# Adaptive layernorm attention followed by token-routed light and heavy attention

A Trainium2 kernel in raw Bass, and a series of changes to it. Each change is traced through the code, then its result is given.

Each engine runs its own program, built by `run_slots`, which walks `END` = 158 slots and issues every listed stage whose phase and lag match the slot. Phase A computes the first attention and layernorm for 16 batches, T stages choose tokens by 50 coordinate-descent iterations, phase L applies the light attention, and phase H gathers 128 routed tokens per batch, attends from them over the batch's 256 tokens and scatters the products back with an add. PE writes eight PSUM banks, the Scalar and Vector engines evacuate them, Pool does normalisation, residual adds and indirect DMAs, and SP stores rows. Buffers are mostly doubled by batch parity. Only semaphore counts in the dictionaries `a`, `r`, `lt` and `hv`, plus a few startup semaphores, order one engine after another.

## The inputs

The reference program's inputs, by name, type and shape:

~~~text
L0_attn_x: float32 [16, 256, 128]
L0_attn_W: float32 [128, 384]
L0_attn_b: float32 [384]
L0_ffn_gamma_light: float32 [128]
L0_ffn_wq_light: float32 [128, 512]
L0_ffn_wkv_light: float32 [128, 1024]
L0_ffn_wo_light: float32 [512, 128]
L0_ffn_q_routing_token: float32 [128]
L0_ffn_kv_routing_token: float32 [128]
L0_ffn_gamma_heavy: float32 [128]
L0_ffn_wq_heavy: float32 [128, 512]
L0_ffn_wkv_heavy: float32 [1024, 128]
L0_ffn_wo_heavy: float32 [512, 128]
L0_c: float32 [16, 128]
L0_wmod: float32 [128, 768]
~~~

## The kernel

This version passes the check below. Parts that the changes do not touch are left out, as marked.

~~~python
from contextlib import ExitStack
import numpy as np
import concourse.bass as bass
from concourse import mybir
from concourse.alu_op_type import AluOpType as ALU
ACT = mybir.ActivationFunctionType
AX = mybir.AxisListType
F32 = mybir.dt.float32
F32R = mybir.dt.float32r
U32 = mybir.dt.uint32
P = 128
B, N, D = 16, 256, 128
C = N // P
HEADS, DH = 8, 64
HID = HEADS * DH
NQ = 128
K_Q, K_KV = NQ * 9 / 8, float(N)
CD_ITERS = 50
LN_EPS = 1e-5
MASKED = -9.0e15
ATTN_SCALE = float(D) ** -0.5
HEAD_SCALE = float(DH) ** -0.5
PAIRS = B // 2
def at_least(eng, sem, value):
    if isinstance(value, int) and value <= 0:
        return
    eng.wait_ge(sem, value)
A_AT = [5 * b // 2 for b in range(B)]
SCORES_AT = A_AT[-1] + 12
H0 = SCORES_AT + 29
L0 = H0 - 4 * B
END = H0 + 4 * B + 16
def run_slots(stages):
    for t in range(END):
        for phase, lag, f, *unit in stages:
            if phase == "A":
                if t - lag in A_AT:
                    f(A_AT.index(t - lag))
            elif phase == "T":
                f(t)
            else:
                b, rest = divmod(t - lag - (L0 if phase == "L" else H0), 4)
                if rest == 0 and 0 <= b < B:
                    f(b, *unit)
def adaln_routed_attention(nc, x, w_attn, b_attn, gamma_l, wq_l, wkv_l, wo_l, q_tok, kv_tok,
                           gamma_h, wq_h, wkv_h, wo_h, c, wmod, out):
    with ExitStack() as ctx:
        def sb(name, shape, dt=F32):
            return ctx.enter_context(nc.sbuf_tensor(name, shape, dt))
        def sem(name):
            return ctx.enter_context(nc.semaphore(name))
        ps = [ctx.enter_context(nc.psum_tensor(f"bank{i}", [P, 512], F32)) for i in range(8)]
        xh_dram = nc.dram_tensor("xh_scratch", [B * N, D], F32).ap()
        mod_rows_dram = nc.dram_tensor("mod_rows_scratch", [B, 4, D], F32).ap()
        out_rows = out.rearrange("b n d -> (b n) d")
        X = sb("X", [P, B, C, D])
# ... lines 57 to 82 left out
        R = 2 * B
# ... lines 84 to 120 left out
        QT = [sb(f"QT{i}", [P, 4, N]) for i in two]
        KT = [sb(f"KT{i}", [P, 4, N]) for i in two]
        V = [sb(f"V{i}", [P, C, HID]) for i in two]
# ... lines 124 to 129 left out
        sb = lambda name, shape, dt=F32: early.enter_context(nc.sbuf_tensor(name, shape, dt))
# ... lines 131 to 166 left out
        xg = [sb(f"xg{i}", [NQ, D]) for i in two]
        xq = [sb(f"xq{i}", [P, NQ]) for i in two]
        rt = [sb(f"rt{i}", [NQ, D]) for i in two]
        x_in = [sem(f"x_in{i}") for i in range(4)]
# ... lines 171 to 182 left out
        a = {n: sem("a_" + n) for n in (
            "xl", "hp", "hT", "qkp", "vp", "qkT", "v", "Sp", "sm", "nmx", "p", "PTp", "PT", "Op", "ri",
            "ao", "x1", "st", "mv", "ve", "rs", "nm", "hn", "hm", "h2", "ss", "ssc", "rn", "s4", "S", "xh",
            "xhd0", "xhd1", "xp", "xhi", "xlo")}
        r = {n: sem("r_" + n) for n in (
            "Sd", "Sp", "rows", "smax", "c", "t", "e", "u", "ln", "na", "sc", "top", "at", "left", "w1", "w", "t1", "selp",
            "selT")}
        lt = {n: sem("l_" + n) for n in (
            "qkp", "vp", "qka", "qkd", "va", "vd", "Sp", "mx", "p", "ri", "pn", "PTp", "PT", "Op", "oTa", "oTd", "outp",
            "fin", "x", "st")}
        hv = {n: sem("h_" + n) for n in (
            "xg0", "xg1", "xqp", "xq", "qp", "q", "kp", "ka", "kd", "vp", "v", "Sp", "mx", "p", "ri", "pn",
            "PTp", "PT", "Op", "oT", "outp", "fin", "out0", "out1")}
        block = ctx.enter_context(nc.Block())
        MOD_FIRST = 4
        ROUNDS = NQ // 8
        HEAVY_PIECES = (4, 6)
        ACT_PT = SCORES_AT - L0 - 6
        SCORE_BANKS = ((0, 7), (2, 3))
        VALUE_BANKS = (6, 4)
        U_FIRST = float(np.float32(np.exp(40.0)))
        SEGMENTS = (0, 17, 33, CD_ITERS - 1)
        ITERATIONS_AT = {SCORES_AT + at: (n, n + count) for at, n, count in (
            (3, 0, 6), (4, 6, 6), (5, 12, 5), (8, 17, 6), (9, 23, 6), (10, 29, 4), (13, 33, 6), (14, 39, 6), (15, 45, 4))}
        LN_AT = [SCORES_AT + at for at in (6, 11, 16)]
        TOP_AT = SCORES_AT + 18
        PACK_AT = TOP_AT + ROUNDS // 2
        A_LAGS = {"s": 4, "x": 13, "h": 2, "qk": 3, "o": 7, "p": 5, "v": 4}
        A_BANKS = {"x": 5, "h": 5, "s": 1, "o": 1, "p": 5, "qk": 1, "v": 5}
        FILL_BANKS = {"x": 6, "h": 5, "s": 2, "o": 3, "p": 4, "qk": 1, "v": 5}
        def a_bank(use, b):
            return (FILL_BANKS if A_AT[b] + A_LAGS[use] < L0 else A_BANKS)[use]
        def evacuation(use, b):
            name, per_batch = {"x": ("xlo", 1), "h": ("hT", 1), "p": ("PT", 1), "v": ("v", 1),
                               "s": ("sm", 2), "o": ("ao", 2), "qk": ("qkT", 2)}[use]
            return a[name], per_batch * (b + 1)
        def emptied(use, b):
            order = sorted((A_AT[i] + lag, n, u, i) for i in range(B) for n, (u, lag) in enumerate(A_LAGS.items())
                           if a_bank(u, i) == a_bank(use, b))
            n = [(u, i) for _, _, u, i in order].index((use, b))
            return evacuation(*order[n - 1][2:]) if n else (None, 0)
        def filled(use):
            last = [b for b in range(B) if A_AT[b] + A_LAGS[use] < L0]
            return evacuation(use, last[-1]) if last else (None, 0)
        @block.sync
        def _(sp):
            for i in range(4):
                sp.dma_start(X[:, 4 * i:4 * i + 4, :, :],
                             x[4 * i:4 * i + 4].rearrange("b (c p) d -> p b c d", p=P)).then_inc(x_in[i], 16)
                if i == 0:
                    sp.dma_start(w_at[:, :], w_attn).then_inc(w_at_in, 16)
            sp.dma_start(wq_raw[:, 0, :], wq_l).then_inc(wl_in, 16)
            sp.dma_start(wkv_raw[:, :], wkv_l).then_inc(wl_in, 16)
            for dst, src in ((bv_bc[:, :], b_attn[2 * D:3 * D]), (tok_bc[:, 0, :], q_tok), (tok_bc[:, 1, :], kv_tok)):
                sp.dma_start(dst, src.rearrange("(a d) -> a d", a=1).broadcast_to([P, D])).then_inc(bc_in, 16)
            sp.wait_ge(fix_done, 3)
            sp.dma_start(mod_rows_dram, mod_fix[:, :, :]).then_inc(mod_out, 16)
            sp.wait_ge(mod_out, 16)
            for i, (lo, hi) in enumerate(((0, MOD_FIRST), (MOD_FIRST, B))):
                sp.dma_start(mod_bc[:, lo:hi].rearrange("p b j d -> p (b j d)"),
                             mod_rows_dram[lo:hi].rearrange("b j d -> (b j d)").rearrange("(a n) -> a n", a=1)
                             .broadcast_to([P, (hi - lo) * 4 * D])).then_inc(mod_in[i], 16)
            def keep_rows(b):
                sp.wait_ge(a["xh"], b + 1)
                sp.dma_start(xh_dram[b * N:(b + 1) * N].rearrange("(c p) d -> p c d", p=P), xhs[b % 2][:, :, :])\
                    .then_inc(a[f"xhd{b % 2}"], 16)
            def store_light(b):
                sp.wait_ge(lt["x"], b + 1)
                sp.dma_start(out[b].rearrange("(c p) d -> p c d", p=P), X[:, b]).then_inc(lt["st"], 16)
            run_slots([("A", 13, keep_rows), ("L", 12, store_light)])
            sp.wait_ge(lt["st"], 16 * B)
            for k in range(2):
                sp.wait_ge(hv[f"out{k}"], 16 * PAIRS)
        @block.gpsimd
        def _(pool):
            pool.memset(ident[:, :], 0.0).then_inc(g_const, 1)
            pool.memset(mask[:, :], 0.0).then_inc(g_const, 1)
            pool.memset(neg_half[:, :], -0.5).then_inc(g_const, 1)
# ... lines 261 to 274 left out
            def rstd1(n, lo, hi):
                pool.wait_ge(ve1_done, n + 1)
                pool.tensor_tensor(rs1[:, lo:hi], ve1[:, lo:hi], neg_half[:, lo:hi], ALU.pow).then_inc(rs1_done, 1)
# ... lines 278 to 287 left out
            def residual(b):
                pool.wait_ge(a["ao"], 2 * b + 2)
                pool.tensor_tensor(X[:, b], X[:, b], ao[b % 2][:, :, :], ALU.add).then_inc(a["x1"], 1)
            def ln2_rstd(b):
                pool.wait_ge(a["ve"], b + 1)
                at_least(pool, a["hn"], 2 * (b - 1))
                pool.tensor_tensor(rs2[b % 2][:, :], ve2[b % 2][:, :], neg_half[:, 0:C], ALU.pow).then_inc(a["rs"], 1)
# ... lines 295 to 307 left out
            def rms(b):
                pool.wait_ge(a["ssc"], b + 1)
                at_least(pool, a["xh"], b - 1)
                pool.tensor_tensor(rn[b % 2][:, :], ssc[b % 2][:, :], neg_half[:, 0:C], ALU.pow).then_inc(a["rn"], 1)
            def xhat(b):
# ... lines 313 to 316 left out
                pool.tensor_tensor(xhs[k][:, :, :], h2[k][:, :, :], rn[k][:, :, None].broadcast_to([P, C, D]), ALU.mult)\
                    .then_inc(a["xh"], 1)
            def normalise(b, u):
                g = 4 * b + u
                pool.wait_ge(lt["ri"], g + 1)
                q = pr[u][:, :].rearrange("p (h t) -> p h t", h=4)
                pool.tensor_tensor(q, q, rinv[u][:, :, None].broadcast_to([P, 4, P]), ALU.mult)\
                    .then_inc(lt["pn"], 1)
            def add_light(b):
                pool.wait_ge(lt["fin"], b + 1)
                pool.tensor_tensor(X[:, b], X[:, b], tmp[b % 2][:, :, :], ALU.add).then_inc(lt["x"], 1)
            def normalise_h(b, u):
                g = 4 * b + u
                pool.wait_ge(hv["ri"], g + 1)
                q = pr[u][:, :].rearrange("p (h t) -> p h t", h=2)
                pool.tensor_tensor(q, q, rinv[u][:, 0:2, None].broadcast_to([P, 2, N]), ALU.mult)\
                    .then_inc(hv["pn"], 1)
            def gather_rows(b):
                at_least(pool, hv["xqp"], b - 1)
                pool.indirect_dma_start(xg[b % 2][:, :], None, xh_dram, bass.IndirectOffsetOnAxis(rows_at[:, b:b + 1], 0))\
                    .then_inc(hv[f"xg{b % 2}"], 16)
            def gather_first(t):
                if t == H0 - 1:
# ... lines 340 to 342 left out
                    gather_rows(0)
            def gather(b):
                if b + 1 < B:
                    gather_rows(b + 1)
            def scatter(b):
                pool.wait_ge(hv["fin"], b + 1)
                if b == 0:
                    pool.wait_ge(lt["st"], 16 * B)
                pool.indirect_dma_start(out_rows, bass.IndirectOffsetOnAxis(rows_at[:, b:b + 1], 0), rt[b % 2][:, :], None,
                                        compute_op=ALU.add).then_inc(hv[f"out{b % 2}"], 16)
            run_slots([("L", 5, normalise, 1), ("A", 12, xhat), ("L", 13, add_light), ("A", 8, ln2_rstd),
                       ("T", 0, gather_first), ("H", 9, normalise_h, 3), ("L", 4, normalise, 0), ("A", 11, rms),
                       ("A", 7, residual), ("H", 6, normalise_h, 0), ("H", 6, normalise_h, 1), ("H", 6, normalise_h, 2),
                       ("H", 1, gather), ("L", 6, normalise, 3), ("H", 19, scatter), ("L", 5, normalise, 2),
                       ("A", 9, modulate)])
        @block.scalar
        def _(act):
            act.preload_act_table_set("natural_log_exp_and_others")
            act.dma_start(c_sb[:, :], c).then_inc(c_in, 16)
            act.dma_start(wmod_sb[:, :], wmod).then_inc(wmod_in, 16)
            for j in range(2):
                act.dma_start(b_col[:, j:j + 1], b_attn[j * D:(j + 1) * D].rearrange("(p a) -> p a", a=1)).then_inc(col_in, 16)
            act.wait_ge(c_in, 16)
# ... lines 366 to 371 left out
            def ln1(b):
                k = b % 2
                act.wait_ge(nm1_done, 1 if b < 4 else 2)
                at_least(act, a["hp"], b - 1)
                for i in range(C):
                    act.activation(xl[k][:, i, :], X[:, b, i, :], ACT.Identity, bias=nm1_bc[:, b, i:i + 1],
                                   scale=rs1_bc[:, b, i:i + 1]).then_inc(a["xl"], 1)
            def h_evac(b):
                act.wait_ge(a["hp"], b + 1)
                at_least(act, a["vp"], b - 1)
                act.activation(hT[b % 2][:, :], ps[a_bank("h", b)][:, 0:N], ACT.Identity, bias=modT[:, 0, b:b + 1],
                               scale=modT[:, 1, b:b + 1]).then_inc(a["hT"], 1)
# ... lines 384 to 409 left out
            def pt_evac_a(b):
                act.wait_ge(a["PTp"], b + 1)
                at_least(act, a["Op"], b - 1)
                act.activation(pta[b % 2][:, :], ps[a_bank("p", b)][:, 0:3 * P], ACT.Copy).then_inc(a["PT"], 1)
            def squares(b):
                k = b % 2
# ... lines 416 to 421 left out
            def xt_hi(b):
                act.wait_ge(a["xp"], b + 1)
                act.activation(XT_hi[:, b, :], ps[a_bank("x", b)][:, 0:N], ACT.Copy).then_inc(a["xhi"], 1)
# ... lines 425 to 436 left out
            def project_evac(b, j):
                act.wait_ge(lt["qkp"], 4 * b + 2 * j + 1)
                at_least(act, lt["Sp"], 2 * (b - 1))
                act.activation((QT, KT)[j][b % 2][:, 0:2, :], ps[0][:, :].rearrange("p (c t) -> p c t", c=2), ACT.Copy)\
                    .then_inc(lt["qka"], 1)
            def q_evac_l(b):
                project_evac(b, 0)
            def k_evac_l(b):
                project_evac(b, 1)
            def v_evac_l(b):
                act.wait_ge(lt["vp"], 2 * b + 1)
                at_least(act, lt["Op"], 2 * (b - 2) + 1)
                act.activation(V[b % 2][:, 0, :], ps[0][:, :], ACT.Copy).then_inc(lt["va"], 1)
            def o_evac(b):
                act.wait_ge(lt["Op"], 2 * b + 1)
                at_least(act, lt["outp"], b)
                act.activation(oT[0][:, :, :], ps[6][:, :].rearrange("p (q t) -> p q t", q=4), ACT.Copy)\
                    .then_inc(lt["oTa"], 1)
            def exps(b, u):
# ... lines 456 to 459 left out
                for i in range(4):
                    act.activation(pr[u][:, i * P:(i + 1) * P], ps[bank][:, i * P:(i + 1) * P], ACT.Exp,
                                   bias=nmx[u][:, i:i + 1],
                                   accum_out=sums[u][:, i:i + 1]).then_inc(lt["p"], 1)
            def pt_evac_act(b, u):
                g = 4 * b + u
                if g < ACT_PT:
                    return
                act.wait_ge(lt["PTp"], g + 1)
                at_least(act, lt["Op"], g // 2 - 1)
                act.wait_ge(lt["PT"], g)
                act.activation(pt[u][:, :], ps[4][:, :], ACT.Copy).then_inc(lt["PT"], 1)
            def xq_evac(b):
                act.wait_ge(hv["xqp"], b + 1)
                act.activation(xq[b % 2][:, :], ps[1][:, 0:NQ], ACT.Copy).then_inc(hv["xq"], 1)
            def k_evac_h(b):
                act.wait_ge(hv["kp"], 2 * b + 1)
                if b < 2:
# ... lines 478 to 488 left out
            def exps_h(b, u):
                g = 4 * b + u
                act.wait_ge(hv["mx"], g + 1)
                if g < 4:
                    act.wait_ge(lt["PTp"], 4 * B - 3 + g)
                at_least(act, hv["PTp"], g - 3)
                bank = SCORE_BANKS[u // 2][u % 2]
                for i in range(2):
                    act.activation(pr[u][:, i * N:(i + 1) * N], ps[bank][:, i * N:(i + 1) * N], ACT.Exp,
                                   bias=nmx[u][:, i:i + 1],
                                   accum_out=sums[u][:, i:i + 1]).then_inc(hv["p"], 1)
            def pt_evac_h(b, u):
                g = 4 * b + u
                act.wait_ge(hv["PTp"], g + 1)
                if g == 0:
                    act.wait_ge(lt["Op"], 2 * B)
                at_least(act, hv["Op"], b)
                act.activation(pt[u][:, :], ps[4][:, :], ACT.Copy).then_inc(hv["PT"], 1)
            run_slots([("A", 6, pt_evac_a), ("H", 8, pt_evac_h, 3), ("H", 3, k_evac_h), ("L", 7, pt_evac_act, 2),
                       ("A", 5, exps_a), ("T", 0, cd_act), ("H", 6, exps_h, 3), ("L", 6, pt_evac_act, 1),
                       ("A", 2, h_evac), ("L", 5, exps, 2), ("L", 3, k_evac_l), ("H", 5, exps_h, 1), ("L", 2, q_evac_l),
                       ("L", 4, exps, 0), ("H", 6, pt_evac_h, 0), ("A", 13, xt_hi), ("H", 5, exps_h, 2),
                       ("A", 3, qk_evac), ("H", 1, xq_evac), ("L", 7, pt_evac_act, 3), ("L", 4, exps, 1),
                       ("L", 6, exps, 3), ("A", 10, squares), ("L", 5, pt_evac_act, 0), ("A", 1, ln1),
                       ("H", 2, q_evac_h), ("L", 9, o_evac), ("H", 7, pt_evac_h, 2), ("H", 4, exps_h, 0), ("A", 9, ln2),
                       ("H", 6, pt_evac_h, 1), ("L", 4, v_evac_l)])
        @block.tensor
        def _(pe):
            def triple(out, weights, moving, start=True, stop=True):
                pe.matmul(out, weights[1], moving[0], start=start, stop=False)
                pe.matmul(out, weights[0], moving[1], start=False, stop=False)
                return pe.matmul(out, weights[0], moving[0], start=False, stop=stop)
            def keep_busy(n):
                for _ in range(n):
                    pe.transpose(ps[0][:, 0:P], ident[:, :], ident[:, :])
            pe.wait_ge(g_tab, 1)
            keep_busy(15)
            pe.wait_ge(c_act, 1)
            pe.transpose(ps[4][:, 0:B], c_s[:, :], ident[0:B, 0:B]).then_inc(cT_ps, 1)
            keep_busy(6)
            pe.wait_ge(cT_sb, 1)
            pe.wait_ge(wmod_in, 16)
            for j in range(2):
                mm = pe.matmul(ps[7][:, j * B:(j + 1) * B], wmod_sb[:, j * D:(j + 1) * D], cT[:, :],
                               start=True, stop=True)
            mm.then_inc(col_ps, 1)
            pe.matmul(ps[6][0:B, :], cT[:, :], wmod_sb[:, 2 * D:6 * D], start=True, stop=True).then_inc(row_ps, 1)
            pe.wait_ge(w_at_in, 16)
            def heavy_piece(t):
                if t not in HEAVY_PIECES:
                    return
                n = HEAVY_PIECES.index(t)
                if n == 0:
                    pe.wait_ge(col_sb, 2)
                    pe.wait_ge(wh_in, 80)
                else:
                    pe.wait_ge(w_split, 4)
                for q in range(4):
                    mm = pe.transpose(ps[7][:, q * P:(q + 1) * P], (wk_hT, wv_hT)[n][:, q, :], ident[:, :])
                mm.then_inc(w_ps, 1)
            def h_transpose(b):
                if b == 0:
                    keep_busy(8)
                pe.wait_ge(a["xl"], 2 * b + 2)
                at_least(pe, *emptied("h", b))
                for i in range(C):
                    mm = pe.transpose(ps[a_bank("h", b)][:, i * P:(i + 1) * P], xl[b % 2][:, i, :], ident[:, :])
                mm.then_inc(a["hp"], 1)
            def query_key(b):
                if b == 0:
                    keep_busy(5)
                pe.wait_ge(a["hT"], b + 1)
                at_least(pe, *emptied("qk", b))
                pe.matmul(ps[a_bank("qk", b)][:, 0:N], w_at[:, 0:D], hT[b % 2][:, :], start=True, stop=True)
                pe.matmul(ps[a_bank("qk", b)][:, N:2 * N], w_at[:, D:2 * D], hT[b % 2][:, :], start=True, stop=True).then_inc(a["qkp"], 1)
            def value_a(b):
                at_least(pe, *emptied("v", b))
                for i in range(C):
                    mm = pe.matmul(ps[a_bank("v", b)][:, i * P:(i + 1) * P], hT[b % 2][:, i * P:(i + 1) * P], w_at[:, 2 * D:3 * D],
                                   start=True, stop=True)
                mm.then_inc(a["vp"], 1)
            def scores_a(b):
                k = b % 2
                if b == 0:
                    keep_busy(12)
                pe.wait_ge(a["qkT"], 2 * b + 2)
                at_least(pe, *emptied("s", b))
                pe.matmul(ps[a_bank("s", b)][:, 0:P], qT[k][:, 0:P], kT[k][:, 0:P], start=True, stop=True)
                pe.matmul(ps[a_bank("s", b)][:, P:3 * P], qT[k][:, P:2 * P], kT[k][:, :], start=True, stop=True).then_inc(a["Sp"], 1)
            def p_transpose_a(b):
                if b == 0:
                    keep_busy(20)
                pe.wait_ge(a["p"], 2 * b + 2)
                at_least(pe, *emptied("p", b))
                for i in range(3):
                    mm = pe.transpose(ps[a_bank("p", b)][:, i * P:(i + 1) * P], sm[b % 2][:, i * P:(i + 1) * P], ident[:, :])
                mm.then_inc(a["PTp"], 1)
            def values_a(b):
                k = b % 2
                pe.wait_ge(a["PT"], b + 1)
                pe.wait_ge(a["v"], b + 1)
                at_least(pe, *emptied("o", b))
                pe.matmul(ps[a_bank("o", b)][:, 0:P], pta[k][:, 0:P], va[k][:, 0, :], start=True, stop=True)
                pe.matmul(ps[a_bank("o", b)][:, P:2 * P], pta[k][:, P:2 * P], va[k][:, 0, :], start=True, stop=False)
                pe.matmul(ps[a_bank("o", b)][:, P:2 * P], pta[k][:, 2 * P:3 * P], va[k][:, 1, :], start=False, stop=True)\
                    .then_inc(a["Op"], 1)
            def x_transpose(b):
                pe.wait_ge(a["xh"], b + 1)
# ... lines 597 to 599 left out
                for i in range(C):
                    mm = pe.transpose(ps[a_bank("x", b)][:, i * P:(i + 1) * P], xhs[b % 2][:, i, :], ident[:, :])
                mm.then_inc(a["xp"], 1)
            def selection(t):
                if t == SCORES_AT + 1:
                    pe.wait_ge(r["Sd"], 2)
                    pe.wait_ge(a["ao"], 2 * B)
                    for i in range(C):
                        mm = pe.transpose(ps[1][0:R, i * P:(i + 1) * P], S_dense[:, i, :], ident[:, :])
                    mm.then_inc(r["Sp"], 1)
                if t == PACK_AT:
                    pe.wait_ge(r["w"], 3)
                    for i in range(4):
                        mm = pe.transpose(ps[1][:, i * R:(i + 1) * R], sel[:, i, :], ident[0:R, 0:R])
                    mm.then_inc(r["selp"], 1)
            def project_half(bank, weights, half, b):
                for i in range(2):
                    c = 2 * half + i
                    mm = triple(ps[bank][:, i * N:(i + 1) * N], [w[:, c * P:(c + 1) * P] for w in weights],
                                (XT_hi[:, b, :], XT_lo[:, b, :]))
                return mm
            def project_q_l(b):
                pe.wait_ge(a["xlo"], b + 1)
# ... lines 623 to 628 left out
            def project_k_l(b):
                pe.wait_ge(lt["qka"], 2 * b + 1)
                project_half(0, K_w, 0, b).then_inc(lt["qkp"], 1)
                pe.wait_ge(lt["qkd"], 2 * b + 1)
                project_half(7, K_w, 1, b).then_inc(lt["qkp"], 1)
            def project_v(b):
                for w in range(C):
                    pe.wait_ge(lt["p"], 16 * b + 4 * w + 4)
                    triple(ps[SCORE_BANKS[0][w]][:, :], [t[:, b, w * P:(w + 1) * P] for t in (XT_hi, XT_lo)],
                           [v[:, :] for v in V_w]).then_inc(lt["vp"], 1)
# ... lines 639 to 654 left out
            def p_transpose(b, u):
# ... lines 656 to 661 left out
                else:
                    pe.wait_ge(lt["PT"], g)
                for i in range(4):
                    mm = pe.transpose(ps[4][:, i * P:(i + 1) * P], pr[u][:, i * P:(i + 1) * P], ident[:, :])
                mm.then_inc(lt["PTp"], 1)
            def values(b):
                if b == 0:
# ... lines 669 to 672 left out
                for w in range(C):
                    pe.wait_ge(lt["PT"], 4 * b + 2 * w + 2)
                    if w == 1:
                        pe.wait_ge(lt["vd"], b + 1)
                    for q in range(4):
                        for i in range(2):
                            h = 2 * q + i
                            mm = pe.matmul(ps[VALUE_BANKS[w]][i * DH:(i + 1) * DH, q * P:(q + 1) * P],
                                           V[b % 2][:, w, h * DH:(h + 1) * DH],
                                           pt[2 * w + i][:, q * P:(q + 1) * P], start=True, stop=True)
                    mm.then_inc(lt["Op"], 1)
            def out_light(b):
                if b == 0:
                    pe.wait_ge(wo_in, 32)
                for w in range(C):
                    pe.wait_ge(lt[("oTa", "oTd")[w]], b + 1)
                    for q in range(4):
                        mm = pe.matmul(ps[6][:, w * D:(w + 1) * D], oT[w][:, q, :], wo_l_sb[:, q, :], start=(q == 0), stop=(q == 3))
                mm.then_inc(lt["outp"], 1)
            def row_transpose(b):
                pe.wait_ge(hv[f"xg{b % 2}"], 16 * (b // 2 + 1))
                if b == 0:
                    pe.wait_ge(r["selT"], 2)
                at_least(pe, hv["xq"], b)
                pe.transpose(ps[1][:, 0:NQ], xg[b % 2][:, :], ident[:, :]).then_inc(hv["xqp"], 1)
            def project_q(b):
                pe.wait_ge(hv["xq"], b + 1)
                if b == 0:
                    pe.wait_ge(lt["va"], B)
                    pe.wait_ge(w_scaled, 1)
                at_least(pe, hv["v"], 2 * b - 1)
                for c in range(4):
                    mm = pe.matmul(ps[0][:, c * NQ:(c + 1) * NQ], QH_w[:, c * P:(c + 1) * P], xq[b % 2][:, :],
                                   start=True, stop=True)
                mm.then_inc(hv["qp"], 1)
# ... lines 708 to 713 left out
            def project_kh_1(b):
                pe.wait_ge(hv["q"], b + 1)
                project_half(0, KH_w, 1, b).then_inc(hv["kp"], 1)
            def project_vh(b):
                for w in range(C):
                    pe.wait_ge(hv["p"], 8 * b + 2 * w + 2)
                    triple(ps[SCORE_BANKS[0][w]][:, :], [t[:, b, w * P:(w + 1) * P] for t in (XT_hi, XT_lo)],
                           [v[:, :] for v in VH_w]).then_inc(hv["vp"], 1)
# ... lines 722 to 732 left out
                            rows, c = slice(i * DH, (i + 1) * DH), 2 * n + m
                            mm = pe.matmul(ps[SCORE_BANKS[n][i]][:, m * N:(m + 1) * N], QT[b % 2][rows, c, 0:NQ],
                                           KT[b % 2][rows, c, :], start=True, stop=True)
                    mm.then_inc(hv["Sp"], 1)
            def p_transpose_h(b, u):
                g = 4 * b + u
                pe.wait_ge(hv["pn"], g + 1)
                if g == 0:
                    pe.wait_ge(lt["oTd"], B)
                at_least(pe, hv["PT"], g)
                for i in range(4):
                    mm = pe.transpose(ps[4][:, i * P:(i + 1) * P], pr[u][:, i * P:(i + 1) * P], ident[:, :])
                mm.then_inc(hv["PTp"], 1)
            def values_h(b):
                pe.wait_ge(hv["v"], 2 * b + 2)
                if b == 0:
                    pe.wait_ge(lt["fin"], B)
                at_least(pe, hv["oT"], b)
                for n in range(2):
                    pe.wait_ge(hv["PT"], 4 * b + 2 * n + 2)
                    for m in range(2):
                        for w in range(C):
                            for i in range(2):
                                c = 2 * n + m
                                h = 2 * c + i
                                mm = pe.matmul(ps[6][i * DH:(i + 1) * DH, c * NQ:(c + 1) * NQ],
                                               V[b % 2][:, w, h * DH:(h + 1) * DH],
                                               pt[2 * n + i][:, (2 * m + w) * P:(2 * m + w + 1) * P],
                                               start=(w == 0), stop=(w == C - 1))
                mm.then_inc(hv["Op"], 1)
            def out_heavy(b):
                pe.wait_ge(hv["oT"], b + 1)
                if b == 0:
                    pe.wait_ge(a["xlo"], B)
                at_least(pe, hv["fin"], b)
                for q in range(4):
                    mm = pe.matmul(ps[5][:, 0:D], oT[b % 2][:, q, :], wo_h_sb[:, q, :], start=(q == 0), stop=(q == 3))
                mm.then_inc(hv["outp"], 1)
            run_slots([("H", 12, out_heavy), ("L", 2, project_q_l), ("L", 9, values), ("L", 8, p_transpose, 3),
                       ("A", 6, p_transpose_a), ("L", 4, scores), ("H", 8, p_transpose_h, 3), ("A", 4, scores_a),
                       ("L", 5, project_v), ("T", 0, heavy_piece), ("H", 1, row_transpose), ("H", 7, p_transpose_h, 1),
# ... lines 774 to 779 left out
        def _(dve):
# ... lines 781 to 791 left out
            def stats1(i):
                dve.wait_ge(x_in[i], 16)
                for b in range(4 * i, 4 * i + 4):
                    for q in range(C):
                        dve.bn_stats(st1[:, b, q, :], X[:, b, q, :]).then_inc(st1_done, 1)
            def mean_var1(n, lo, hi):
                dve.wait_ge(st1_done, C * hi)
                mean_var(st1[:, lo:hi, :, :].rearrange("p b c s -> p (b c) s"), [t1[:, i, C * lo:C * hi] for i in range(5)],
                         mean1[:, C * lo:C * hi], ve1[:, C * lo:C * hi], mv1_sums, mv1_parts, ve1_done, n)
            def neg_mean_rstd(n, lo, hi):
                dve.wait_ge(rs1_done, n + 1)
                dve.scalar_tensor_tensor(nm1[:, C * lo:C * hi], mean1[:, C * lo:C * hi], -1.0, rs1[:, C * lo:C * hi],
                                         ALU.mult, ALU.mult).then_inc(nm1_done, 1)
# ... lines 805 to 841 left out
            def split(w, source, gamma, n):
                dve.tensor_scalar(w[0][:, :], source, gamma, None, ALU.mult).then_inc(w_hi, 1)
                dve.wait_ge(w_hi, n + 1)
                dve.scalar_tensor_tensor(w[1][:, :], source, gamma, w[0][:, :].bitcast(F32), ALU.mult, ALU.subtract)\
                    .then_inc(w_split, 1)
# ... lines 847 to 849 left out
            def weights(t):
# ... lines 851 to 858 left out
                elif t - 1 in HEAVY_PIECES:
                    n = HEAVY_PIECES.index(t - 1)
                    dve.wait_ge(w_ps, n + 1)
                    split((KH_w, VH_w)[n], ps[7][:, :], gam_col[:, 1:2], 3 + n)
            def late_mean(t):
                if t == 2:
                    neg_mean_rstd(1, 4, B)
# ... lines 866 to 878 left out
            def neg_max_a(b):
                k = b % 2
                dve.wait_ge(a["sm"], 2 * b + 2)
                dve.tensor_scalar(nmxa[k][:, :], mxa[k][:, :], -1.0, None, ALU.mult).then_inc(a["nmx"], 1)
            def recip_a(b):
                dve.wait_ge(a["p"], 2 * b + 2)
                at_least(dve, a["ao"], 2 * (b - 1))
                dve.reciprocal(rinva[b % 2][:, :], suma[b % 2][:, :]).then_inc(a["ri"], 1)
            def attn_out(b):
                k = b % 2
                dve.wait_ge(a["ri"], b + 1)
                dve.wait_ge(a["Op"], b + 1)
                if b in (0, MOD_FIRST):
                    dve.wait_ge(mod_in[b // MOD_FIRST], 16)
                at_least(dve, a["x1"], b - 1)
                for i in range(C):
                    dve.scalar_tensor_tensor(ao[k][:, i, :], ps[a_bank("o", b)][:, i * P:(i + 1) * P], rinva[k][:, i:i + 1],
                                             mod_bc[:, b, 0, :], ALU.mult, ALU.mult).then_inc(a["ao"], 1)
            def ln2_stats(b):
                dve.wait_ge(a["x1"], b + 1)
                for i in range(C):
                    dve.bn_stats(st2[b % 2][:, i, :], X[:, b, i, :]).then_inc(a["st"], 1)
            def aggregate(b):
                dve.wait_ge(a["st"], 2 * b + 2)
                for i in range(C):
                    dve.bn_aggr(mv2[b % 2][:, i, :], st2[b % 2][:, i, :]).then_inc(a["mv"], 1)
            def var_eps(b):
                dve.wait_ge(a["mv"], 2 * b + 2)
                at_least(dve, a["rs"], b - 1)
                dve.tensor_scalar(ve2[b % 2][:, :], mv2[b % 2][:, :, 1], LN_EPS, None, ALU.add).then_inc(a["ve"], 1)
# ... lines 909 to 914 left out
            def norm_squares(b):
                dve.wait_ge(a["ss"], 2 * b + 2)
                at_least(dve, a["rn"], b - 1)
                dve.tensor_scalar(ssc[b % 2][:, :], ss[b % 2][:, :], 1e-24, 1.0 / D, ALU.max, ALU.mult).then_inc(a["ssc"], 1)
# ... lines 919 to 926 left out
            def keep_scores(b):
                dve.wait_ge(a["s4"], 4 * b + 4)
                dve.tensor_copy(S_all[:, b, :, :], s4[b % 2][:, :].rearrange("p (c t) -> p c t", c=C)).then_inc(a["S"], 1)
            def xt_lo(b):
                dve.wait_ge(a["xhi"], b + 1)
                dve.tensor_tensor(XT_lo[:, b, :], ps[a_bank("x", b)][:, 0:N], XT_hi[:, b, :].bitcast(F32), ALU.subtract)\
                    .then_inc(a["xlo"], 1)
            def project_evac(b, j):
                dve.wait_ge(lt["qkp"], 4 * b + 2 * j + 2)
                at_least(dve, lt["Sp"], 2 * (b - 1))
                dve.tensor_copy((QT, KT)[j][b % 2][:, 2:4, :],
                                ps[7][:, :].rearrange("p (c t) -> p c t", c=2)).then_inc(lt["qkd"], 1)
            def q_evac_l(b):
                project_evac(b, 0)
            def k_evac_l(b):
                project_evac(b, 1)
            def v_evac_l(b):
                dve.wait_ge(lt["vp"], 2 * b + 2)
                at_least(dve, lt["Op"], 2 * (b - 2) + 2)
                dve.tensor_copy(V[b % 2][:, 1, :], ps[7][:, :]).then_inc(lt["vd"], 1)
            def o_evac_l(b):
                dve.wait_ge(lt["Op"], 2 * b + 2)
                at_least(dve, lt["outp"], b)
                dve.tensor_copy(oT[1][:, :, :], ps[VALUE_BANKS[1]][:, :].rearrange("p (q t) -> p q t", q=4))\
                    .then_inc(lt["oTd"], 1)
            def neg_max(b, u):
                g = 4 * b + u
                dve.wait_ge(lt["Sp"], g // 2 + 1)
                dve.tensor_reduce(nmx[u][:, :], ps[SCORE_BANKS[u // 2][u % 2]][:, :].rearrange("p (h t) -> p h t", h=4),
                                  AX.X, ALU.max, negate=True).then_inc(lt["mx"], 1)
            def recip(b, u):
                g = 4 * b + u
                dve.wait_ge(lt["p"], 4 * g + 4)
                dve.reciprocal(rinv[u][:, :], sums[u][:, :]).then_inc(lt["ri"], 1)
            def pt_evac(b, u):
                g = 4 * b + u
                if g >= ACT_PT:
                    return
                dve.wait_ge(lt["PTp"], g + 1)
                at_least(dve, lt["Op"], g // 2 - 1)
                dve.tensor_copy(pt[u][:, :], ps[4][:, :]).then_inc(lt["PT"], 1)
            def finish_light(b):
                dve.wait_ge(lt["outp"], b + 1)
                at_least(dve, lt["x"], b - 1)
                dve.tensor_tensor(tmp[b % 2][:, :, :], ps[6][:, 0:C * D].rearrange("p (c d) -> p c d", c=C),
                                  mod_bc[:, b, 3:4, :].broadcast_to([P, C, D]), ALU.mult).then_inc(lt["fin"], 1)
            def score_rows():
                dve.wait_ge(a["S"], B)
# ... lines 975 to 1027 left out
            def keep_selected():
                dve.wait_ge(r["selp"], 1)
                dve.tensor_copy(rows_at[:, :], ps[1][:, 3 * R:3 * R + B]).then_inc(r["selT"], 1)
                dve.tensor_copy(selT[:, :, :].rearrange("p n r -> p (n r)"), ps[1][:, 0:4 * R]).then_inc(r["selT"], 1)
# ... lines 1032 to 1046 left out
            def select_2(t):
                iterations(t, 1)
                if TOP_AT <= t < PACK_AT:
                    top_round(2 * (t - TOP_AT) + 1)
            def select_3(t):
                iterations(t, 2)
                if t == SCORES_AT:
# ... lines 1054 to 1058 left out
                if t == TOP_AT:
                    weights_kv()
            def k_evac_h(b):
                dve.wait_ge(hv["kp"], 2 * b + 2)
                if b < 2:
                    dve.wait_ge(lt["Sp"], 2 * (B - 1 + b))
                at_least(dve, hv["Sp"], 2 * (b - 1))
                dve.tensor_copy(KT[b % 2][:, 2:4, :], ps[0][:, :].rearrange("p (c t) -> p c t", c=2)).then_inc(hv["kd"], 1)
            def v_evac_h(b):
                if b < 2:
                    dve.wait_ge(lt["Op"], 2 * (B - 1 + b))
                at_least(dve, hv["Op"], b - 1)
                for w in range(C):
                    dve.wait_ge(hv["vp"], 2 * b + w + 1)
                    dve.tensor_scalar(V[b % 2][:, w, :], ps[SCORE_BANKS[0][w]][:, :], selT[:, w, B + b:B + b + 1], None,
                                      ALU.mult).then_inc(hv["v"], 1)
            def neg_max_h(b, u):
                g = 4 * b + u
                dve.wait_ge(hv["Sp"], g // 2 + 1)
                dve.tensor_reduce(nmx[u][:, 0:2], ps[SCORE_BANKS[u // 2][u % 2]][:, :].rearrange("p (h t) -> p h t", h=2),
                                  AX.X, ALU.max, negate=True).then_inc(hv["mx"], 1)
            def recip_h(b, u):
                g = 4 * b + u
                dve.wait_ge(hv["p"], 2 * g + 2)
                dve.reciprocal(rinv[u][:, 0:2], sums[u][:, 0:2]).then_inc(hv["ri"], 1)
            def o_evac_h(b):
                dve.wait_ge(hv["Op"], b + 1)
                if b < 2:
                    dve.wait_ge(lt["outp"], B)
                at_least(dve, hv["outp"], b - 1)
                dve.tensor_copy(oT[b % 2][:, :, :], ps[6][:, :].rearrange("p (q t) -> p q t", q=4)).then_inc(hv["oT"], 1)
            def finish_heavy(b):
                k = b % 2
                dve.wait_ge(hv["outp"], b + 1)
                at_least(dve, hv[f"out{k}"], 16 * (b // 2))
                dve.scalar_tensor_tensor(rt[k][:, :], ps[5][:, 0:D], selT[:, 2, b:b + 1], mod_bc[:, b, 3, :],
                                         ALU.mult, ALU.mult).then_inc(hv["fin"], 1)
            run_slots([("H", 4, k_evac_h), ("T", 0, late_mean), ("H", 5, recip_h, 0), ("H", 4, neg_max_h, 0),
                       ("H", 5, neg_max_h, 3), ("L", 6, neg_max, 3), ("H", 6, recip_h, 1), ("L", 9, o_evac_l),
                       ("A", 5, neg_max_a), ("T", 0, select_1), ("L", 4, neg_max, 0), ("L", 5, recip, 1),
                       ("A", 11, route), ("H", 4, neg_max_h, 1), ("A", 5, v_evac), ("L", 7, recip, 3),
                       ("A", 8, ln2_stats), ("L", 2, q_evac_l), ("L", 4, neg_max, 1), ("H", 7, recip_h, 3),
                       ("A", 8, aggregate), ("A", 4, mask_max), ("A", 11, norm_squares), ("L", 5, v_evac_l),
                       ("H", 12, finish_heavy), ("H", 6, recip_h, 2), ("L", 7, pt_evac, 2), ("A", 9, neg_mean_rstd2),
                       ("T", 0, select_2), ("H", 4, neg_max_h, 2), ("T", 0, weights), ("L", 3, k_evac_l),
                       ("A", 11, keep_scores), ("A", 7, attn_out), ("H", 6, v_evac_h), ("A", 8, var_eps),
                       ("L", 5, pt_evac, 0), ("H", 10, o_evac_h), ("L", 5, recip, 2), ("T", 0, select_3),
                       ("A", 13, xt_lo), ("L", 6, pt_evac, 1), ("L", 4, recip, 0), ("L", 7, pt_evac, 3),
                       ("A", 5, recip_a), ("L", 11, finish_light), ("L", 4, neg_max, 2)])
_INS = ["L0_attn_x", "L0_attn_W", "L0_attn_b", "L0_ffn_gamma_light", "L0_ffn_wq_light", "L0_ffn_wkv_light",
        "L0_ffn_wo_light", "L0_ffn_q_routing_token", "L0_ffn_kv_routing_token", "L0_ffn_gamma_heavy",
        "L0_ffn_wq_heavy", "L0_ffn_wkv_heavy", "L0_ffn_wo_heavy", "L0_c", "L0_wmod"]
def kernel(**inputs):
    import numpy as _np
    import concourse.bacc as _bacc
    from concourse import mybir as _mybir
# ... lines 1115 to 1117 left out
    for name in _INS:
        arr = _np.ascontiguousarray(inputs[name])
        arrays[f"in_{name}"] = arr
        args.append(nc.dram_tensor(f"in_{name}", arr.shape, _mybir.dt.from_np(arr.dtype), kind="ExternalInput").ap())
    out = nc.dram_tensor("out", (B, N, D), F32, kind="ExternalOutput").ap()
    adaln_routed_attention(nc, *args, out)
    r = _run(nc, [arrays], core_ids=[0])
    return r.results[0]["out"]
~~~

## The check

Each version is built for the chip and then run in the instruction-level simulator with its race detector on. The run must end, and the outputs must be finite and agree with the reference within bounds. A version can fail by a data race (a PSUM bank conflict among them), a semaphore race, a deadlock, NaN or inf, wrong values, a read of memory that it has not written, or a refusal by the build. The simulator fills memory that was never written with NaN and refuses most reads of bytes that still belong to an earlier tile.

## Change 1, to the kernel above

~~~diff
--- before.py
+++ after.py
@@ -200,6 +200,7 @@
         ACT_PT = SCORES_AT - L0 - 6
         SCORE_BANKS = ((0, 7), (2, 3))
         VALUE_BANKS = (6, 4)
+        LAST_PT_BANKS = (4, 1)
         U_FIRST = float(np.float32(np.exp(40.0)))
         SEGMENTS = (0, 17, 33, CD_ITERS - 1)
         ITERATIONS_AT = {SCORES_AT + at: (n, n + count) for at, n, count in (
@@ -353,7 +354,7 @@
             run_slots([("L", 5, normalise, 1), ("A", 12, xhat), ("L", 13, add_light), ("A", 8, ln2_rstd),
                        ("T", 0, gather_first), ("H", 9, normalise_h, 3), ("L", 4, normalise, 0), ("A", 11, rms),
                        ("A", 7, residual), ("H", 6, normalise_h, 0), ("H", 6, normalise_h, 1), ("H", 6, normalise_h, 2),
-                       ("H", 1, gather), ("L", 6, normalise, 3), ("H", 19, scatter), ("L", 5, normalise, 2),
+                       ("H", 1, gather), ("H", 17, scatter), ("L", 6, normalise, 3), ("L", 5, normalise, 2),
                        ("A", 9, modulate)])
         @block.scalar
         def _(act):
@@ -547,16 +548,12 @@
                     mm = pe.transpose(ps[7][:, q * P:(q + 1) * P], (wk_hT, wv_hT)[n][:, q, :], ident[:, :])
                 mm.then_inc(w_ps, 1)
             def h_transpose(b):
-                if b == 0:
-                    keep_busy(8)
                 pe.wait_ge(a["xl"], 2 * b + 2)
                 at_least(pe, *emptied("h", b))
                 for i in range(C):
                     mm = pe.transpose(ps[a_bank("h", b)][:, i * P:(i + 1) * P], xl[b % 2][:, i, :], ident[:, :])
                 mm.then_inc(a["hp"], 1)
             def query_key(b):
-                if b == 0:
-                    keep_busy(5)
                 pe.wait_ge(a["hT"], b + 1)
                 at_least(pe, *emptied("qk", b))
                 pe.matmul(ps[a_bank("qk", b)][:, 0:N], w_at[:, 0:D], hT[b % 2][:, :], start=True, stop=True)
@@ -569,8 +566,6 @@
                 mm.then_inc(a["vp"], 1)
             def scores_a(b):
                 k = b % 2
-                if b == 0:
-                    keep_busy(12)
                 pe.wait_ge(a["qkT"], 2 * b + 2)
                 at_least(pe, *emptied("s", b))
                 pe.matmul(ps[a_bank("s", b)][:, 0:P], qT[k][:, 0:P], kT[k][:, 0:P], start=True, stop=True)
~~~

The change adds the constant `LAST_PT_BANKS`, moves Pool's `scatter` from lag 19 to 17 and ahead of `normalise` 3, and drops the first-batch `keep_busy` calls from `h_transpose`, `query_key` and `scores_a`. Two things are to be checked: whether the increments of `hv["fin"]` and `lt["st"]` awaited by `scatter` need no later Pool work, and whether the three functions' remaining waits order every operand and bank.

`scatter(b)` now stands in slot `H0 + 4b + 17`, with `H0` = 78. `hv["fin"]` at b + 1 comes from `finish_heavy`, whose printed Pool inputs include `normalise_h`, lags 6 and 9, and the previous batch's `gather`, lag 1 (`gather_first` for b = 0). `finish_heavy(b)` also awaits `16 * (b // 2)` on `hv[f"out{k}"]`, scatters no later than b - 2. For b = 0, `lt["st"]` at 256 takes 16 stores behind `lt["x"]`; the last `add_light` is in slot 87 and `scatter(0)` in slot 95. All of this precedes `scatter` on Pool. The last light `normalise` is in slot 80, so its place in the list beside `scatter` orders nothing.

A `keep_busy` transpose wrote `ps[0]` with no wait and no `then_inc`, so dropping it drops no edge. `h_transpose(0)` keeps `a["xl"]` at 2, both `ln1` writes; `query_key(0)` keeps `a["hT"]` at 1; `scores_a(0)` keeps `a["qkT"]` at 2. They use banks 5, 1 and 2, and `emptied` sorts each first on its bank. Operands and banks stay ordered.

Verdict: it passes the check.

Result: the version passed the check.

## Change 2, on top of change 1

~~~diff
--- before.py
+++ after.py
@@ -192,7 +192,7 @@
             "fin", "x", "st")}
         hv = {n: sem("h_" + n) for n in (
             "xg0", "xg1", "xqp", "xq", "qp", "q", "kp", "ka", "kd", "vp", "v", "Sp", "mx", "p", "ri", "pn",
-            "PTp", "PT", "Op", "oT", "outp", "fin", "out0", "out1")}
+            "PTp", "PT", "PTd", "Op", "oT", "outp", "fin", "out0", "out1")}
         block = ctx.enter_context(nc.Block())
         MOD_FIRST = 4
         ROUNDS = NQ // 8
@@ -500,6 +500,8 @@
                                    accum_out=sums[u][:, i:i + 1]).then_inc(hv["p"], 1)
             def pt_evac_h(b, u):
                 g = 4 * b + u
+                if b == B - 1 and u % 2:
+                    return
                 act.wait_ge(hv["PTp"], g + 1)
                 if g == 0:
                     act.wait_ge(lt["Op"], 2 * B)
@@ -519,14 +521,9 @@
                 pe.matmul(out, weights[1], moving[0], start=start, stop=False)
                 pe.matmul(out, weights[0], moving[1], start=False, stop=False)
                 return pe.matmul(out, weights[0], moving[0], start=False, stop=stop)
-            def keep_busy(n):
-                for _ in range(n):
-                    pe.transpose(ps[0][:, 0:P], ident[:, :], ident[:, :])
             pe.wait_ge(g_tab, 1)
-            keep_busy(15)
             pe.wait_ge(c_act, 1)
             pe.transpose(ps[4][:, 0:B], c_s[:, :], ident[0:B, 0:B]).then_inc(cT_ps, 1)
-            keep_busy(6)
             pe.wait_ge(cT_sb, 1)
             pe.wait_ge(wmod_in, 16)
             for j in range(2):
@@ -571,8 +568,6 @@
                 pe.matmul(ps[a_bank("s", b)][:, 0:P], qT[k][:, 0:P], kT[k][:, 0:P], start=True, stop=True)
                 pe.matmul(ps[a_bank("s", b)][:, P:3 * P], qT[k][:, P:2 * P], kT[k][:, :], start=True, stop=True).then_inc(a["Sp"], 1)
             def p_transpose_a(b):
-                if b == 0:
-                    keep_busy(20)
                 pe.wait_ge(a["p"], 2 * b + 2)
                 at_least(pe, *emptied("p", b))
                 for i in range(3):
@@ -734,9 +729,18 @@
                 pe.wait_ge(hv["pn"], g + 1)
                 if g == 0:
                     pe.wait_ge(lt["oTd"], B)
-                at_least(pe, hv["PT"], g)
+                bank = 4
+                if b == B - 1:
+                    bank = LAST_PT_BANKS[u % 2]
+                    if u % 2:
+                        pe.wait_ge(hv["xq"], B)
+                        at_least(pe, hv["PTd"], u // 2)
+                    else:
+                        pe.wait_ge(hv["PT"], 4 * b + u // 2)
+                else:
+                    at_least(pe, hv["PT"], g)
                 for i in range(4):
-                    mm = pe.transpose(ps[4][:, i * P:(i + 1) * P], pr[u][:, i * P:(i + 1) * P], ident[:, :])
+                    mm = pe.transpose(ps[bank][:, i * P:(i + 1) * P], pr[u][:, i * P:(i + 1) * P], ident[:, :])
                 mm.then_inc(hv["PTp"], 1)
             def values_h(b):
                 pe.wait_ge(hv["v"], 2 * b + 2)
@@ -744,7 +748,11 @@
                     pe.wait_ge(lt["fin"], B)
                 at_least(pe, hv["oT"], b)
                 for n in range(2):
-                    pe.wait_ge(hv["PT"], 4 * b + 2 * n + 2)
+                    if b == B - 1:
+                        pe.wait_ge(hv["PT"], 4 * b + n + 1)
+                        pe.wait_ge(hv["PTd"], n + 1)
+                    else:
+                        pe.wait_ge(hv["PT"], 4 * b + 2 * n + 2)
                     for m in range(2):
                         for w in range(C):
                             for i in range(2):
@@ -1067,6 +1075,11 @@
                     dve.wait_ge(hv["vp"], 2 * b + w + 1)
                     dve.tensor_scalar(V[b % 2][:, w, :], ps[SCORE_BANKS[0][w]][:, :], selT[:, w, B + b:B + b + 1], None,
                                       ALU.mult).then_inc(hv["v"], 1)
+            def pt_evac_last(b, u):
+                if b == B - 1:
+                    dve.wait_ge(hv["PTp"], 4 * b + u + 1)
+                    dve.wait_ge(hv["Op"], b)
+                    dve.tensor_copy(pt[u][:, :], ps[LAST_PT_BANKS[1]][:, :]).then_inc(hv["PTd"], 1)
             def neg_max_h(b, u):
                 g = 4 * b + u
                 dve.wait_ge(hv["Sp"], g // 2 + 1)
@@ -1076,6 +1089,12 @@
                 g = 4 * b + u
                 dve.wait_ge(hv["p"], 2 * g + 2)
                 dve.reciprocal(rinv[u][:, 0:2], sums[u][:, 0:2]).then_inc(hv["ri"], 1)
+            def recip_late(b):
+                if b < B - 1:
+                    recip_h(b, 3)
+            def recip_last(b):
+                if b == B - 1:
+                    recip_h(b, 3)
             def o_evac_h(b):
                 dve.wait_ge(hv["Op"], b + 1)
                 if b < 2:
@@ -1088,7 +1107,7 @@
                 at_least(dve, hv[f"out{k}"], 16 * (b // 2))
                 dve.scalar_tensor_tensor(rt[k][:, :], ps[5][:, 0:D], selT[:, 2, b:b + 1], mod_bc[:, b, 3, :],
                                          ALU.mult, ALU.mult).then_inc(hv["fin"], 1)
-            run_slots([("H", 4, k_evac_h), ("T", 0, late_mean), ("H", 5, recip_h, 0), ("H", 4, neg_max_h, 0),
+            run_slots([("H", 7, pt_evac_last, 1), ("H", 8, pt_evac_last, 3), ("H", 4, k_evac_h), ("T", 0, late_mean), ("H", 5, recip_h, 0), ("H", 4, neg_max_h, 0),
                        ("H", 5, neg_max_h, 3), ("L", 6, neg_max, 3), ("H", 6, recip_h, 1), ("L", 9, o_evac_l),
                        ("A", 5, neg_max_a), ("T", 0, select_1), ("L", 4, neg_max, 0), ("L", 5, recip, 1),
                        ("A", 11, route), ("H", 4, neg_max_h, 1), ("A", 5, v_evac), ("L", 7, recip, 3),
~~~

The change removes `keep_busy` and, for the last heavy batch, sends odd-unit transposes to bank 1, where `pt_evac_last` evacuates them on the Vector engine under `hv["PTd"]`. Two things are to be checked: whether every last-batch wait on `hv["PT"]`, `hv["PTd"]` and `hv["PTp"]` matches the transpose or copy it stands for, and whether `pt_evac_last` waits on nothing needing later Vector work.

Batches 0 to 14 leave `hv["PT"]` and `hv["PTp"]` at 60, and `at_least(pe, hv["PT"], g)` there lets the shared slot list run only in unit order. In batch 15 bank 4 takes unit 0 at `hv["PT"]` 60 and unit 2 at 61, after unit 0's copy. Bank 1 takes unit 1 at `hv["xq"]` 16, after the last `xq_evac`, and unit 3 at `hv["PTd"]` 1. Copies wait for `hv["PTp"]` at 61, 62, 63 and 64, each unit's own transposes, which the Trainium skill's TensorE page says complete in program order. `values_h` wants 61 and 1, then 62 and 2. Every count matches its producer.

`pt_evac_last` 1 is in slot 145 and 3 in slot 146. Unit 1 needs `recip_h` 0 and 1, slots 143 and 144; unit 3 needs `recip_h` 3, slot 145. `hv["Op"]` at 15 is `values_h(14)`, fed by `v_evac_h(14)` and `o_evac_h(13)`, both slot 140. All are earlier Vector work. The deleted fillers signalled nothing.

Verdict: it passes the check.

Result: the version passed the check.

## Change 3, to the kernel above

~~~diff
--- before.py
+++ after.py
@@ -555,8 +555,6 @@
                     mm = pe.transpose(ps[a_bank("h", b)][:, i * P:(i + 1) * P], xl[b % 2][:, i, :], ident[:, :])
                 mm.then_inc(a["hp"], 1)
             def query_key(b):
-                if b == 0:
-                    keep_busy(5)
                 pe.wait_ge(a["hT"], b + 1)
                 at_least(pe, *emptied("qk", b))
                 pe.matmul(ps[a_bank("qk", b)][:, 0:N], w_at[:, 0:D], hT[b % 2][:, :], start=True, stop=True)
~~~

The change removes the five filler transposes into `ps[0]` that `query_key` issued for the first batch. Two things are to be checked: whether the waits on `a["hT"]` and `emptied("qk", b)` alone order the first matmuls' operands and bank, and whether no later reader of `ps[0]` relies on data those fillers wrote.

`h_evac(0)` writes `hT[0]` with one activation that increments `a["hT"]`, and `query_key(0)` waits for 1. The weights `w_at` are covered by `pe.wait_ge(w_at_in, 16)` ahead of the PE slots. Since 0 + 3 is below `L0` = 14, `a_bank("qk", 0)` takes bank 1 from `FILL_BANKS`. Among the phase A uses of bank 1, slot 3 sorts first, so `emptied("qk", 0)` gives `(None, 0)`; batch 1, slot 5, waits for `a["qkT"]` at 2. Operands and bank are ordered by these lines; the fillers read `ident` and wrote bank 0.

Each filler was `pe.transpose(ps[0][:, 0:P], ident[:, :], ident[:, :])` without `then_inc`, so no count could release a reader of `ps[0]` because of it. `project_k_l` refills all 512 columns through `triple` with `start=True` before `lt["qkp"]`, which `project_evac` awaits; `project_v` does so before `lt["vp"]`, and `project_q` refills them by four plain `pe.matmul` calls with `start=True` before `hv["qp"]`. The Trainium skill's PSUM page states that a group's first matmul overwrites, so filler data never enters a sum.

Verdict: it passes the check.

Result: the version passed the check.

## Change 4, on top of change 2

~~~diff
--- before.py
+++ after.py
@@ -502,6 +502,8 @@
                 g = 4 * b + u
                 if b == B - 1 and u % 2:
                     return
+                if b == B - 1:
+                    g = 4 * b + u // 2
                 act.wait_ge(hv["PTp"], g + 1)
                 if g == 0:
                     act.wait_ge(lt["Op"], 2 * B)
@@ -1111,12 +1113,12 @@
                        ("H", 5, neg_max_h, 3), ("L", 6, neg_max, 3), ("H", 6, recip_h, 1), ("L", 9, o_evac_l),
                        ("A", 5, neg_max_a), ("T", 0, select_1), ("L", 4, neg_max, 0), ("L", 5, recip, 1),
                        ("A", 11, route), ("H", 4, neg_max_h, 1), ("A", 5, v_evac), ("L", 7, recip, 3),
-                       ("A", 8, ln2_stats), ("L", 2, q_evac_l), ("L", 4, neg_max, 1), ("H", 7, recip_h, 3),
+                       ("A", 8, ln2_stats), ("L", 2, q_evac_l), ("L", 4, neg_max, 1), ("H", 7, recip_late),
                        ("A", 8, aggregate), ("A", 4, mask_max), ("A", 11, norm_squares), ("L", 5, v_evac_l),
                        ("H", 12, finish_heavy), ("H", 6, recip_h, 2), ("L", 7, pt_evac, 2), ("A", 9, neg_mean_rstd2),
                        ("T", 0, select_2), ("H", 4, neg_max_h, 2), ("T", 0, weights), ("L", 3, k_evac_l),
                        ("A", 11, keep_scores), ("A", 7, attn_out), ("H", 6, v_evac_h), ("A", 8, var_eps),
-                       ("L", 5, pt_evac, 0), ("H", 10, o_evac_h), ("L", 5, recip, 2), ("T", 0, select_3),
+                       ("L", 5, pt_evac, 0), ("H", 6, recip_last), ("H", 10, o_evac_h), ("L", 5, recip, 2), ("T", 0, select_3),
                        ("A", 13, xt_lo), ("L", 6, pt_evac, 1), ("L", 4, recip, 0), ("L", 7, pt_evac, 3),
                        ("A", 5, recip_a), ("L", 11, finish_light), ("L", 4, neg_max, 2)])
 _INS = ["L0_attn_x", "L0_attn_W", "L0_attn_b", "L0_ffn_gamma_light", "L0_ffn_wq_light", "L0_ffn_wkv_light",
~~~

The change recomputes `g` as `4 * b + u // 2` in `pt_evac_h` for the last batch and moves that batch's unit-3 reciprocal to lag 6 through `recip_late` and `recip_last`. Two things are to be checked: whether the `hv["PTp"]` value awaited for each even unit covers that unit's transpose into `ps[4]`, and whether `hv["ri"]` still counts units in order.

Batches 0 to 14 leave `hv["PTp"]` and `hv["PT"]` at 60. In batch 15 units 0 to 3 go to banks 4, 1, 4 and 1 and raise `hv["PTp"]` to 61, 62, 63 and 64. `pt_evac_h(15, 0)` has g = 60 and waits for 61, its own transposes. `pt_evac_h(15, 2)` now has g = 61 and waits for 62, the count that unit 1's transposes into bank 1 produce. It then reads `ps[4]` into `pt[2]`. On PE, `p_transpose_h(15, 2)` writes `ps[4]` from `pr[2]` after `pe.wait_ge(hv["PT"], 4 * b + u // 2)`, that is 61, which unit 0's copy alone supplies. Neither access waits for the other.

On the Vector engine `recip_h` 0 is in slot 143, and `recip_h` 1, `recip_h` 2 and `recip_last` follow in list order in slot 144, so `hv["ri"]` does count in order.

The Scalar read and the PE write of bank 4 can therefore coincide. The Trainium skill's PSUM page makes that a hardware collision, and even without overlap a copy that comes first carries unit 0's data.

Verdict: it fails with a data race.

Result: the version failed with a data race.

~~~text
PsumBankConflict: PSUM bank conflict (core 0): PE WRITE(bank4) and the earlier Activation READ(bank4) both use PSUM bank 4, partitions 0-31, and nothing orders them: the earlier instruction is Activation instruction #815 and engine PE is only synchronized with Activation instructions through #814. Two engines may not access one 2048-byte PSUM bank within the same 32-partition quadrant at the same time, reads included and whether or not their bytes overlap (here partitions 0-127 on Activation and 0-127 on PE): the bank is one single-ported RAM per partition and the hardware does not arbitrate. On trn2 the NEFF runs to completion and NRT reports TRAINIUM_NC_ERROR_TYPE_PSUM_COLLISION (NRT_EXEC_COMPLETED_WITH_ERR, code 1004), a colliding read can return corrupted data and a colliding Activation or DVE write is mostly dropped; measured for every pairing of a PE write, an Activation read or write and a DVE read or write in one block, clean across quadrants and across banks. Order the two with a semaphore wait, or put them on different banks. (neuron-cc's scheduler fences such pairs, in a pass concourse does not run; Tile serializes the accesses to each PSUM bank.)
[cut]
~~~

## Change 5, on top of change 2

~~~diff
--- before.py
+++ after.py
@@ -1111,12 +1111,12 @@
                        ("H", 5, neg_max_h, 3), ("L", 6, neg_max, 3), ("H", 6, recip_h, 1), ("L", 9, o_evac_l),
                        ("A", 5, neg_max_a), ("T", 0, select_1), ("L", 4, neg_max, 0), ("L", 5, recip, 1),
                        ("A", 11, route), ("H", 4, neg_max_h, 1), ("A", 5, v_evac), ("L", 7, recip, 3),
-                       ("A", 8, ln2_stats), ("L", 2, q_evac_l), ("L", 4, neg_max, 1), ("H", 7, recip_h, 3),
+                       ("A", 8, ln2_stats), ("L", 2, q_evac_l), ("L", 4, neg_max, 1), ("H", 7, recip_late),
                        ("A", 8, aggregate), ("A", 4, mask_max), ("A", 11, norm_squares), ("L", 5, v_evac_l),
                        ("H", 12, finish_heavy), ("H", 6, recip_h, 2), ("L", 7, pt_evac, 2), ("A", 9, neg_mean_rstd2),
                        ("T", 0, select_2), ("H", 4, neg_max_h, 2), ("T", 0, weights), ("L", 3, k_evac_l),
                        ("A", 11, keep_scores), ("A", 7, attn_out), ("H", 6, v_evac_h), ("A", 8, var_eps),
-                       ("L", 5, pt_evac, 0), ("H", 10, o_evac_h), ("L", 5, recip, 2), ("T", 0, select_3),
+                       ("L", 5, pt_evac, 0), ("H", 6, recip_last), ("H", 10, o_evac_h), ("L", 5, recip, 2), ("T", 0, select_3),
                        ("A", 13, xt_lo), ("L", 6, pt_evac, 1), ("L", 4, recip, 0), ("L", 7, pt_evac, 3),
                        ("A", 5, recip_a), ("L", 11, finish_light), ("L", 4, neg_max, 2)])
 _INS = ["L0_attn_x", "L0_attn_W", "L0_attn_b", "L0_ffn_gamma_light", "L0_ffn_wq_light", "L0_ffn_wkv_light",
~~~

The change moves the last heavy batch's unit-3 reciprocal from lag 7 to lag 6 by replacing `recip_h` 3 with `recip_late` and adding `recip_last`. Two things are to be checked: whether `hv["ri"]` still rises once per unit in the order `normalise_h` assumes, and whether the `hv["p"]` count awaited by `recip_last` is reachable without Vector work placed after it.

For batches 0 to 14 `recip_late` calls `recip_h(b, 3)` at lag 7, the old slot; for batch 15 only `recip_last` does, at lag 6, so each unit has one reciprocal. In batch 15 `recip_h` 0 runs in slot 143. Slot 144 holds `recip_h` 1, then `recip_h` 2, then `recip_last` in list order on a strict FIFO queue, so `hv["ri"]` passes 61, 62, 63 and 64. `normalise_h` waits for `g + 1`, which is unit order, and unit 3 reads `rinv[3]` at 64. The order holds.

`recip_last` waits for `hv["p"]` at 2 * 63 + 2 = 128, all 16 * 4 * 2 activations of `exps_h`. `exps_h(15, 3)` awaits `hv["mx"]` at 64, from `neg_max_h` 3 in slot 143, and `hv["PTp"]` at 60, the transposes of batch 14, whose last reciprocal was in slot 141. The move passes `o_evac_h(14)` and `pt_evac_last` 1; these raise `hv["oT"]` to 15 and `hv["PTd"]` to 1, awaited by `out_heavy(14)`, `values_h(15)` and unit 3's transposes. `exps_h(15, 3)` needs none of them.

Verdict: it passes the check.

Result: the version passed the check.

## Change 6, on top of change 2

~~~diff
--- before.py
+++ after.py
@@ -500,8 +500,6 @@
                                    accum_out=sums[u][:, i:i + 1]).then_inc(hv["p"], 1)
             def pt_evac_h(b, u):
                 g = 4 * b + u
-                if b == B - 1 and u % 2:
-                    return
                 act.wait_ge(hv["PTp"], g + 1)
                 if g == 0:
                     act.wait_ge(lt["Op"], 2 * B)
@@ -521,9 +519,14 @@
                 pe.matmul(out, weights[1], moving[0], start=start, stop=False)
                 pe.matmul(out, weights[0], moving[1], start=False, stop=False)
                 return pe.matmul(out, weights[0], moving[0], start=False, stop=stop)
+            def keep_busy(n):
+                for _ in range(n):
+                    pe.transpose(ps[0][:, 0:P], ident[:, :], ident[:, :])
             pe.wait_ge(g_tab, 1)
+            keep_busy(15)
             pe.wait_ge(c_act, 1)
             pe.transpose(ps[4][:, 0:B], c_s[:, :], ident[0:B, 0:B]).then_inc(cT_ps, 1)
+            keep_busy(6)
             pe.wait_ge(cT_sb, 1)
             pe.wait_ge(wmod_in, 16)
             for j in range(2):
@@ -1111,12 +1114,12 @@
                        ("H", 5, neg_max_h, 3), ("L", 6, neg_max, 3), ("H", 6, recip_h, 1), ("L", 9, o_evac_l),
                        ("A", 5, neg_max_a), ("T", 0, select_1), ("L", 4, neg_max, 0), ("L", 5, recip, 1),
                        ("A", 11, route), ("H", 4, neg_max_h, 1), ("A", 5, v_evac), ("L", 7, recip, 3),
-                       ("A", 8, ln2_stats), ("L", 2, q_evac_l), ("L", 4, neg_max, 1), ("H", 7, recip_h, 3),
+                       ("A", 8, ln2_stats), ("L", 2, q_evac_l), ("L", 4, neg_max, 1), ("H", 7, recip_late),
                        ("A", 8, aggregate), ("A", 4, mask_max), ("A", 11, norm_squares), ("L", 5, v_evac_l),
                        ("H", 12, finish_heavy), ("H", 6, recip_h, 2), ("L", 7, pt_evac, 2), ("A", 9, neg_mean_rstd2),
                        ("T", 0, select_2), ("H", 4, neg_max_h, 2), ("T", 0, weights), ("L", 3, k_evac_l),
                        ("A", 11, keep_scores), ("A", 7, attn_out), ("H", 6, v_evac_h), ("A", 8, var_eps),
-                       ("L", 5, pt_evac, 0), ("H", 10, o_evac_h), ("L", 5, recip, 2), ("T", 0, select_3),
+                       ("L", 5, pt_evac, 0), ("H", 6, recip_last), ("H", 10, o_evac_h), ("L", 5, recip, 2), ("T", 0, select_3),
                        ("A", 13, xt_lo), ("L", 6, pt_evac, 1), ("L", 4, recip, 0), ("L", 7, pt_evac, 3),
                        ("A", 5, recip_a), ("L", 11, finish_light), ("L", 4, neg_max, 2)])
 _INS = ["L0_attn_x", "L0_attn_W", "L0_attn_b", "L0_ffn_gamma_light", "L0_ffn_wq_light", "L0_ffn_wkv_light",
~~~

The change drops the early return for odd last-batch units from `pt_evac_h`, restores `keep_busy` with its two startup calls, and moves the last unit-3 reciprocal to lag 6. Two things are to be checked: whether each last-batch `pt[u]` has one writer, taking the right bank, with `hv["PT"]` counts matching their waits, and whether `recip_last` keeps the order of `hv["ri"]`.

In batch 15 unit 1's transposes go to bank `LAST_PT_BANKS[1]` = 1 and bring `hv["PTp"]` to 62. `pt_evac_last(15, 1)` waits for `hv["PTp"]` at 62 and `hv["Op"]` at 15, then copies `ps[1]` into `pt[1]` on the Vector engine. Without the early return, `pt_evac_h(15, 1)` has g = 61, waits for the same 62 and 15, and copies `ps[4]`, unit 0's bank, into `pt[1]` on the Scalar engine. The Scalar copy raises `hv["PT"]` and the Vector copy `hv["PTd"]`; neither engine waits for the other's count. Two unordered writers share `pt[1]`, and one takes the wrong bank.

A second fault follows: unit 2's transposes await `hv["PT"]` at 61, unit 0's copy, while unit 1's Scalar copy may still read bank 4. They come after unit 1's transposes on PE and also await `hv["pn"]` at 63, while the double write waits for nothing beyond `hv["PTp"]` at 62 and `hv["Op"]` at 15; either fault is enough to fail.

`recip_last` follows `recip_h` 1 and 2 in slot 144, so `hv["ri"]` keeps its order. The writes of `pt[1]` race.

Verdict: it fails with a data race.

Result: the version failed with a data race.

~~~text
RaceCondition: Single-core race (core 0)
WRITE(pt1) without proper synchronization with prior op WRITE(pt1) which is Activation instruction #815, but this WRITE is only synchronized with Activation instructions through #813.
Prior Instruction I-2637 : ACT Activation wait:S[h_Op]>=15 out=[dt.float32@pt1_set:[[512, 128], [1, 512]]] in=[dt.float32@bank4_set:[[512, 128], [1, 512]], 0, 1, 0] func=ActivationFunctionType.Copy  update:S[h_PT]++1
Current Instruction I-8450 : DVE TensorCopy wait:S[h_Op]>=15 out=[dt.float32@pt1_set:[[512, 128], [1, 512]]] in=[dt.float32@bank1_set:[[512, 128], [1, 512]]]  update:S[h_PTd]++1
~~~
